# A change to a kernel

A Trainium2 kernel in Tile for eight cores. Each change is traced through the code before it is run; then its result is given, and at the end why.

## The inputs

From the reference program:

~~~python
kernel_name = 'mk_prb_d1_jaxref_r8_3ebd5c'
~~~

The reference program's inputs, by name, type and shape, before any split over the cores:

~~~text
L0_attn_hidden_states: bfloat16 [16, 512, 128]
L0_attn_Wq: bfloat16 [128, 128]
L0_attn_bq: bfloat16 [128]
L0_attn_Wk: bfloat16 [128, 128]
L0_attn_bk: bfloat16 [128]
L0_attn_Wv: bfloat16 [128, 128]
L0_attn_bv: bfloat16 [128]
L0_attn_Wo: bfloat16 [128, 128]
L0_attn_bo: bfloat16 [128]
L0_attn_rel_k: bfloat16 [41, 8]
L0_attn_rel_v: bfloat16 [41, 8]
L0_ffn_g1: bfloat16 [128]
L0_ffn_g2: bfloat16 [128]
L0_ffn_Wq: bfloat16 [128, 128]
L0_ffn_Wkc: bfloat16 [32, 128]
L0_ffn_Wvc: bfloat16 [32, 128]
L0_ffn_Wo: bfloat16 [128, 128]
L0_ffn_Wr: bfloat16 [8, 128]
L0_ffn_expert_bias: bfloat16 [8]
L0_ffn_sW1: bfloat16 [128, 128]
L0_ffn_sW2: bfloat16 [128, 128]
L0_ffn_sW3: bfloat16 [128, 128]
L0_ffn_eW1: bfloat16 [8, 128, 128]
L0_ffn_eW2: bfloat16 [8, 128, 128]
L0_ffn_eW3: bfloat16 [8, 128, 128]
~~~

## The kernel

This version passes the check below. Parts that the changes do not touch are left out, as marked.

~~~python
import numpy as np
import ml_dtypes
import concourse.tile as tile
import concourse.bass as bass
from concourse import mybir
F32 = mybir.dt.float32
F32R = mybir.dt.float32r
BF = mybir.dt.bfloat16
AF = mybir.ActivationFunctionType
OP = mybir.AluOpType
AX = mybir.AxisListType
BIG = 1e30
def input_shard_spec():
    return {"L0_attn_hidden_states": (("core_a", "core_b", "hbm"), None, None)}
def _consts():
    c = {}
    c["ident"] = np.eye(128)
    sel = np.zeros((128, 16, 32)); mr0 = np.zeros((128, 16, 32))
    for o in range(128):
        sel[o, o // 8, o % 8] = 1
        mr0[o, o // 8, 8:24] = 1
    c["sel"] = sel.reshape(128, 512); c["mr0"] = mr0.reshape(128, 512)
# ... lines 23 to 49 left out
    c["mbd"] = mbd.reshape(128, 32); c["seli"] = seli.reshape(128, 128)
    return c
def kernel(tc, ins, outs):
    nc = tc.nc
    V, A, G, T = nc.vector, nc.scalar, nc.gpsimd, nc.tensor
    def full(t):
        return t[tuple(slice(None) for _ in t.shape)]
    A_ = lambda n: full(ins["L0_attn_" + n])
    F_ = lambda n: full(ins["L0_ffn_" + n])
# ... lines 59 to 67 left out
    from contextlib import ExitStack
    RT32 = float(np.sqrt(32.0))
    with ExitStack() as es:
        P1 = es.enter_context(tc.sbuf_pool(name="p1", bufs=1))
        PA = es.enter_context(tc.sbuf_pool(name="pa", bufs=2))
        DP = es.enter_context(tc.tile_pool(name="dp", bufs=1, space=bass.MemoryType.DRAM))
        cur, kept = {}, {}
        def once(pool, shape, dt, name, **k):
            if name not in kept:
                kept[name] = pool.tile(shape, dt, name=name, **k)
            return kept[name]
        def ring(shape, dt=F32, name="S"):
            return cur["ps"].tile(shape, dt, name=name, tag="S", bufs=cur["nS"])
        def misc(shape, dt=F32, name="M"):
            return cur["ps"].tile(shape, dt, name=name, tag="M", bufs=cur["nM"])
        def avb(shape, name):
            return cur["ps"].tile(shape, F32, name=name, tag="AV", bufs=1)
        def mm(out, lhsT, rhs, start, stop=True, **k):
            T.matmul(out, lhsT=lhsT, rhs=rhs, start=start, stop=stop, skip_group_check=True, **k)
        cur.update(ps=es.enter_context(tc.psum_pool(name="ps", bufs=1)), nS=2, nM=3)
        def natural(t, b):
            return t[:, 512 * b:512 * b + 512].rearrange("d (p t) -> d t p", t=4)
        X = P1.tile([128, 8, 128], BF, name="X")
        for b in range(2):
            (nc.scalar if b else nc.sync).dma_start(out=X[:, 4 * b:4 * b + 4, :], in_=x[b].rearrange("(p q) e -> p q e", q=4))
        CF = P1.tile([128, 640], F32, name="CF")
        CB = P1.tile([128, w], BF, name="CB")
        C = {n: CB[:, offs[n][0]:offs[n][0] + offs[n][1]] for n in names}
        ID, IDF, MQ = C["ident"], CF[:, 0:128], CF[:, 128:640]
        def load(ap, shape, name, eng=nc.sync):
            t = P1.tile(shape, BF, name=name)
            eng.dma_start(out=t[:], in_=ap)
            return t
        nc.scalar.dma_start(out=CF[:], in_=cf_d[:, :])
        nc.scalar.dma_start(out=CB[:], in_=cb_d[:, :])
        fWq = load(F_("Wq"), [128, 128], "fWq")
        fWkc = load(F_("Wkc"), [32, 128], "fWkc")
        g12 = P1.tile([128, 2], BF, name="g12")
# ... lines 106 to 111 left out
        cols = P1.tile([128, 4], BF, name="cols")
# ... lines 113 to 120 left out
        bvb = P1.tile([128, 128], BF, name="bvb")
        nc.sync.dma_start(out=bvb[:], in_=A_("bv").partition_broadcast(128))
        rvb = P1.tile([128, 2, 8], BF, name="rvb")
        nc.sync.dma_start(out=rvb[:], in_=bass.AP(rvt, 0, [[0, 128], [320, 2], [1, 8]]))
        aWo = load(A_("Wo"), [128, 128], "aWo")
        bob = P1.tile([128, 128], BF, name="bob")
# ... lines 127 to 129 left out
        ebb = P1.tile([128, 8], BF, name="ebb")
        nc.sync.dma_start(out=ebb[:], in_=F_("expert_bias").partition_broadcast(128))
        Wn = {}
        for n in ("1", "3", "2"):
            t = P1.tile([128, 9, 128], BF, name="Wn" + n)
# ... lines 135 to 137 left out
        Qs = P1.tile([97, 4, 1024], BF, name="Qs", tag="u2")
        Ks = P1.tile([97, 1024], BF, name="Ks")
        wsrc = P1.tile([128, 512], BF, name="wsrc")
        V.memset(wsrc[:], 0.0)
        nc.gpsimd.dma_start(out=Ks[96:97, :], in_=rows_d[:, 0:1024])
        nc.gpsimd.dma_start(out=Qs[96:97, :, :].rearrange("p a b -> p (a b)"), in_=rows_d[:, 1024:5120])
        def warm(n, rhs):
            pj = ring([128, 512])
            for _ in range(n):
                mm(pj[:], wsrc[:, 0:128], rhs, True)
        warm(28, wsrc[:])
        neg = P1.tile([128, 16], F32, name="neg")
        G.memset(neg[:], -0.5)
        wup = P1.tile([128, 1], F32, name="wup")
        A.activation(out=wup[:], in_=neg[:, 0:1], func=AF.Exp)
        zf = P1.tile([128, 128], F32, name="zf")
        G.memset(zf[:], 0.0)
        G.memset(zf[:, 64:96], 1.0)
        VF = P1.tile([128, 2, 8, 128], F32R, name="VF", tag="u1")
        V.tensor_copy(out=VF[:, 0], in_=zf[:].unsqueeze(1).to_broadcast([128, 8, 128]))
        for s in range(4):
            V.tensor_copy(out=VF[:, 1, :, 32 * s:32 * s + 32],
                          in_=(zf[:, 64:96] if s == 3 else zf[:, 0:32]).unsqueeze(1).to_broadcast([128, 8, 32]))
        rkrep = P1.tile([41, 4, 32], BF, name="rkrep")
        TB = P1.tile([128, 4, 70], BF, name="TB")
        rwt = [P1.tile([128, 4, 4, 101], BF, name=f"rw{i}") for i in range(2)]
        NRS = 3
        rst = [P1.tile([128, 16 * 288 + 96], BF, name=f"rs{i}") for i in range(NRS)]
        st = P1.tile([128, 8, 6], F32, name="st")
        mv = P1.tile([128, 8, 2], F32, name="mv")
        vv = P1.tile([128, 2, 2, 4], F32, name="vv")
        nmr = P1.tile([128, 8], F32, name="nmr")
        xnb = P1.tile([128, 8, 128], BF, name="xnb", tag="xnb")
        nx = P1.tile([128, 8, 128], F32, name="nx")
        g12f = P1.tile([128, 2], F32, name="g12f")
        V.tensor_copy(out=g12f[:, 0:1], in_=g12[:, 0:1])
        nh = P1.tile([128, 1024], BF, name="nh")
        nl = P1.tile([128, 1024], BF, name="nl")
        xnT = P1.tile([128, 1024], BF, name="xnT")
        for b in range(2):
# ... lines 178 to 188 left out
            for t in range(4):
                V.tensor_scalar(out=nx[:, 4 * b + t, :], in0=X[:, 4 * b + t, :], scalar1=mv[:, 4 * b + t, 0:1],
                                scalar2=vv[:, b, 1, t:t + 1], op0=OP.subtract, op1=OP.mult)
                T.transpose(ptr[:, t, :], nx[:, 4 * b + t, :], IDF)
            A.activation(out=natural(nh, b), in_=ptr[:], func=AF.Identity, scale=g12f[:, 0:1])
            V.scalar_tensor_tensor(out=natural(nl, b), in0=ptr[:], scalar=g12f[:, 0:1], in1=natural(nh, b), op0=OP.mult, op1=OP.subtract)
        ptw = misc([128, 8, 128], BF)
        T.transpose(ptw[:, 0, :], fWq[:], ID)
        T.transpose(ptw[:, 1, 0:32], fWkc[:], ID[0:32, 0:32])
        T.transpose(ptw[:, 2, 0:32], fWvc[:], ID[0:32, 0:32])
        WqTr = P1.tile([128, 4, 3, 32], BF, name="WqTr")
        WkTr = P1.tile([128, 3, 32], BF, name="WkTr")
        WvfT = P1.tile([128, 32], BF, name="WvfT")
# ... lines 202 to 204 left out
        def fproj(b, h):
            cl = slice(512 * b, 512 * b + 512)
            wt = WkTr[:] if h < 0 else WqTr[:, h]
            dst = Ks[:, cl] if h < 0 else Qs[:, h, cl]
            lo = 32 if h < 0 else 64
            pq = misc([96, 512])
            mm(pq[:], wt.rearrange("p a b -> p (a b)"), nh[:, cl], True, False)
            mm(pq[:], wt.rearrange("p a b -> p (a b)"), nl[:, cl], False)
            A.copy(out=dst[0:96], in_=pq[:])
            V.tensor_tensor(out=dst[lo:lo + 32], in0=pq[lo:lo + 32], in1=dst[lo:lo + 32], op=OP.subtract)
        def fvals(b):
            pv = misc([128, 4, 32])
            for t in range(4):
                cl = slice(512 * b + t * 128, 512 * b + t * 128 + 128)
                mm(pv[:, t, :], nh[:, cl], WvfT[:], t == 0, False)
                mm(pv[:, t, :], nl[:, cl], WvfT[:], False)
            V.tensor_copy(out=VF[:, 0, 4 * b:4 * b + 4, 0:32], in_=pv[:])
            V.tensor_copy(out=VF[:, 1, 4 * b:4 * b + 4, 32:64], in_=pv[:])
# ... lines 223 to 225 left out
        WT = {n: P1.tile([128, 9, 128], BF, name="WT" + n) for n in ("1", "3", "2")}
        WofT = P1.tile([128, 128], F32, name="WofT")
        WrT = P1.tile([128, 8], BF, name="WrT")
        WvT = P1.tile([128, 128], BF, name="WvT")
        WoT = P1.tile([128, 128], BF, name="WoT")
        SELQ = P1.tile([128, 512], BF, name="SELQ")
        D = P1.tile([128, 1], F32, name="D")
        bqk = P1.tile([128, 8], F32, name="bqk")
        WqTx = P1.tile([128, 512], BF, name="WqTx")
        WkTx = P1.tile([128, 512], BF, name="WkTx")
        Qn = P1.tile([128, 2, 4, 512], BF, name="Qn")
        Kn = P1.tile([128, 2, 4, 512], BF, name="Kn")
        MT = P1.tile([128, 128 * 8], BF, name="MT")
        MR = P1.tile([128, 160], BF, name="MR")
        ML = P1.tile([128, 160], BF, name="ML")
        Va = P1.tile([128, 16, 17, 16], BF, name="Va")
        BV = P1.tile([128, 2, 16, 8], F32, name="BV")
        xn = nx
        RS = {}
        def late_memsets():
            with tc.issue_after(pw0.ins):
                late_memsets_()
# ... lines 248 to 262 left out
        def xnt(b):
            ptb = misc([128, 4, 128], BF)
            for t in range(4 * b, 4 * b + 4):
                A.activation(out=xnb[:, t, :], in_=X[:, t, :], func=AF.Identity, scale=vv[:, b, 0, t % 4:t % 4 + 1], bias=nmr[:, t:t + 1])
                T.transpose(ptb[:, t % 4, :], xnb[:, t, :], ID)
            A.copy(out=natural(xnT, b), in_=ptb[:])
        def selw():
            cf = P1.tile([128, 2], F32, name="cf_")
            V.tensor_copy(out=cf[:], in_=cols[:, 2:4])
            V.tensor_tensor(out=D[:], in0=cf[:, 0:1], in1=cf[:, 1:2], op=OP.subtract)
            V.scalar_tensor_tensor(out=SELQ[:], in0=C["mr0"], scalar=D[:], in1=C["sel"], op0=OP.mult, op1=OP.add)
            pwk = misc([128, 512])
            mm(pwk[:], aWk[:], C["sel"], True)
            A.copy(out=WkTx[:], in_=pwk[:])
            pwq = misc([128, 512])
            mm(pwq[:], aWq[:], SELQ[:], True)
            A.copy(out=WqTx[:], in_=pwq[:])
        def selb():
            pb = misc([128, 16])
            for hg in range(4):
                mm(pb[:, hg:hg + 1], SELQ[:, hg * 128:hg * 128 + 128], cols[:, 0:1], hg == 0)
            for hg in range(4):
                mm(pb[:, 4 + hg:5 + hg], C["sel"][:, hg * 128:hg * 128 + 128], cols[:, 1:2], False, False)
                mm(pb[:, 4 + hg:5 + hg], C["sel"][:, hg * 128:hg * 128 + 128], cols[:, 3:4], False)
            V.tensor_copy(out=bqk[:], in_=pb[:, 0:8])
        def qk(b, hg, k):
            pq = misc([128, 512])
            mm(pq[:], (WkTx if k else WqTx)[:, hg * 128:hg * 128 + 128], xnT[:, b * 512:b * 512 + 512], True)
            if k:
                V.scalar_tensor_tensor(out=Kn[:, b, hg, :], in0=pq[:], scalar=bqk[:, 4 + hg:5 + hg], in1=C["ind"], op0=OP.add, op1=OP.add)
            else:
                V.scalar_tensor_tensor(out=Qn[:, b, hg, :], in0=pq[:], scalar=bqk[:, hg:hg + 1], in1=MQ, op0=OP.add, op1=OP.mult)
        def reltabs():
            V.tensor_copy(out=rkrep[:, :, 0:8], in_=rk41[:].unsqueeze(1).to_broadcast([41, 4, 8]))
            pt_ = misc([128, 70])
            mm(pt_[:], rkrep[:].rearrange("p a b -> p (a b)"), C["ohk"][0:41, :], True)
            for g in range(4):
                V.tensor_copy(out=TB[32 * g:32 * g + 32, g, :], in_=pt_[32 * g:32 * g + 32, :])
# ... lines 301 to 303 left out
            ft = P1.tile([128, 4, 8], BF, name="ft")
            V.tensor_copy(out=ft[:], in_=pf_[:])
            fd = DP.tile([512, 8], BF, name="fd")
# ... lines 307 to 311 left out
        def wts1():
            p_ = misc([128, 4, 128], BF)
            T.transpose(p_[:, 0, :], aWv[:], ID)
            T.transpose(p_[:, 1, :], fWo[:], ID)
            T.transpose(p_[:, 2, :], aWo[:], ID)
            T.transpose(p_[:, 3, 0:8], fWr[:], ID[0:8, 0:8])
            V.tensor_copy(out=WvT[:], in_=p_[:, 0, :])
            V.tensor_copy(out=WofT[:], in_=p_[:, 1, :])
# ... lines 320 to 324 left out
        def vals(b):
            pvv = misc([128, 4, 128])
            for t in range(4):
                mm(pvv[:, t, :], xnT[:, (4 * b + t) * 128:(4 * b + t) * 128 + 128], WvT[:], t == 0)
            for v in range(2):
                V.tensor_tensor(out=Va[:, 8 * b + v:8 * b + 8:2, 0:16, 0:8], in0=pvv[:].rearrange("p t (h d) -> p t h d", d=8),
                                in1=BV[:, v].unsqueeze(1).to_broadcast([128, 4, 16, 8]), op=OP.add)
        def near(b, hg, qt):
            u = 4 * b + hg
            rw = rwt[u % 2]
            pr_ = misc([128, 280])
            mm(pr_[:], Qn[:, b, hg, qt * 128:qt * 128 + 128], TB[:].rearrange("p a b -> p (a b)"), True)
            (A.copy if u < 2 else V.tensor_copy)(out=rw[:, qt, :, 0:70], in_=pr_[:].rearrange("p (a b) -> p a b", a=4))
            if qt == 3:
                rd = once(DP, [128, 1616], BF, f"rd{u}")
                nc.sync.dma_start(out=rd[:], in_=rw[:].rearrange("p a b c -> p (a b c)"))
                rs = RS[u] = rst[u % NRS]
                rsv = rs[:, 0:16 * 288].rearrange("p (a c) -> p a c", c=288)
                for i in range(4):
                    src = bass.AP(rd[:].tensor, 32 * i * 1616 + 31, [[1615, 32], [101, 16], [1, 70]])
                    nc.sync.dma_start(out=rsv[32 * i:32 * i + 32, :, 96 + 32 * i + 13:96 + 32 * i + 83], in_=src)
        def moew(n, lo, hi):
            pa = misc([128, 8, 128], BF)
            for e in range(lo, hi):
                T.transpose(pa[:, e - lo, :], Wn[n][:, e, :], ID)
            A.copy(out=WT[n][:, lo:hi, :], in_=pa[:, 0:hi - lo, :])
        from functools import partial as F
        qcs, cms = {}, {}
        cpad = [P1.tile([128, 4, 4, 32], BF, name=f"cpad{i}") for i in range(2)]
        subs = {}
        def sub_a(u, g):
            b, hg = u // 4, u % 4
            if g == 0:
                cms[u] = PA.tile([128, 4, 4], F32, name="cm")
            s = subs[u, g] = misc([128, 4, 96])
            for qt in range(4):
                q0 = qt * 128
                lo = min(max(q0 - 32, 0), 320)
                mm(s[:, qt, :], Qn[32 * g:32 * g + 32, b, hg, q0:q0 + 128], Kn[32 * g:32 * g + 32, b, hg, lo:lo + 192:2], qt == 0, False)
        def sub_b(u, g):
            rs, s = RS[u], subs[u, g]
            for qt in range(4):
                q0 = qt * 128
                lo = min(max(q0 - 32, 0), 320)
                k0, k1 = max(q0 - 32, 0), min(q0 + 160, 512)
                base = (qt * 4 + g) * 288 + 96 + k0 - q0 + 32
                mm(s[:, qt, (k0 - lo) // 2:(k1 - lo) // 2], ID, rs[:, base:base + k1 - k0:2], False)
            V.tensor_reduce(out=cms[u][:, :, g], in_=s[:], axis=AX.X, op=OP.max)
        def set_c(u, off):
            b, hg = u // 4, u % 4
            cp = cpad[u % 2]
            V.tensor_scalar(out=cp[:, :, :, 24], in0=cms[u][:], scalar1=-1.0, scalar2=-off, op0=OP.mult, op1=OP.add)
            pc_ = misc([128, 4, 128])
            for qt in range(4):
                mm(pc_[:, qt, :], cp[:, qt].rearrange("p a b -> p (a b)"), ID, qt == 0)
            qc = qcs[u] = PA.tile([128, 512], BF, name="qc")
            V.tensor_tensor(out=qc[:], in0=pc_[:].rearrange("p a b -> p (a b)"), in1=Qn[:, b, hg, :], op=OP.add)
        pre = [F(fproj, 0, 2), F(fproj, 0, 3), F(xnt, 0), selw, selb, F(qk, 0, 0, 0), late_memsets, reltabs]
        pre += [F(near, 0, 0, qt) for qt in range(4)] + [F(fproj, 1, h) for h in (-1, 0, 1)] + [F(fvals, 1)] + [F(fproj, 1, h) for h in (2, 3)]
        pre += [F(qk, 0, 0, 1), F(qk, 0, 1, 0)] + [F(near, 0, 1, qt) for qt in range(4)] + [F(qk, 0, 1, 1), wts1, F(vals, 0)]
        pre += [F(f, 0, g) for g in range(4) for f in (sub_a, sub_b)] + [F(set_c, 0, 60.0), F(qk, 0, 2, 0), F(qk, 0, 2, 1)]
        class Filler:
            def __init__(self, items, slots):
                self.items, self.n, self.k, self.done = items, slots, 0, 0
            def __call__(self):
                self.k += 1
                upto = min(len(self.items), -(-len(self.items) * self.k // (self.n - 2)))
                while self.done < upto:
                    self.items[self.done]()
                    self.done += 1
        OA = P1.tile([128, 8, 4, 32], F32, name="OA")
        RR = P1.tile([128, 160], F32, name="RR")
        def ffn_out(b, pr, po):
            pe_ = PA.tile([128, 512], F32, name="pe_")
            V.tensor_copy(out=pe_[:], in_=po[:])
            pt3 = misc([128, 4, 128])
            for t in range(4):
                T.transpose(pt3[:, t, :], pe_[:, t:512:4], IDF)
            rl = RR[:, 128 + 16 * b + 8 * pr:136 + 16 * b + 8 * pr].rearrange("p (t h) -> p t h", t=4)
            V.reciprocal(out=rl, in_=pt3[:, :, 64:128:32])
            V.tensor_tensor(out=OA[:, 4 * b:4 * b + 4, 2 * pr:2 * pr + 2, :],
                            in0=pt3[:, :, 0:64].rearrange("p t (h d) -> p t h d", h=2),
                            in1=rl.unsqueeze(3).to_broadcast([128, 4, 2, 32]), op=OP.mult)
        fill = Filler(pre, 16)
        for b in range(2):
            for pr in range(2):
                po = avb([128, 512], "po")
                for kt in range(4):
                    s = ring([128, 2, 512])
                    for j in range(2):
                        h = 2 * pr + j
                        mm(s[:, j, :], Ks[:, b * 512 + kt * 128:b * 512 + kt * 128 + 128], Qs[:, h, b * 512:b * 512 + 512], True)
                    p = PA.tile([128, 2, 512], F32R, name="pfx", tag="pt", bufs=6)
                    A.activation(out=p[:], in_=s[:], func=AF.Exp, scale=1.0 / RT32)
                    for j in range(2):
                        mm(po[:], VF[:, j, b * 4 + kt, :], p[:, j, :], kt == 0 and j == 0, kt == 3 and j == 1)
                    fill()
                ffn_out(b, pr, po)
        X2 = OA[:].rearrange("p t h d -> p t (h d)")
        ss = P1.tile([128, 2, 8], F32, name="ss")
        junk = P1.tile([128, 128], F32, name="junk")
        lg = P1.tile([128, 8, 8], F32, name="lg")
        tk = P1.tile([128, 8, 8], F32, name="tk")
        CBR = {}
        OTs = {}
        def res_a(b):
            po2 = misc([128, 4, 128])
            for t in range(4):
                T.transpose(po2[:, t, :], OA[:, 4 * b + t].rearrange("p h d -> p (h d)"), IDF)
            OT = PA.tile([128, 4, 128], F32, name="OT", tag="pe_")
            A.copy(out=OT[:], in_=po2[:])
            OTs[b] = OT
        def res_b(b):
            OT = OTs[b]
# ... lines 439 to 452 left out
        def res2_a(b):
            cl = slice(512 * b, 512 * b + 512)
            pt2 = misc([128, 4, 128])
            for t in range(4):
                T.transpose(pt2[:, t, :], nx[:, 4 * b + t, :], IDF)
            p2 = pt2[:].rearrange("p a b -> p (a b)")
            A.activation(out=nh[:, cl], in_=p2, func=AF.Identity, scale=g12f[:, 1:2])
            V.scalar_tensor_tensor(out=nl[:, cl], in0=p2, scalar=g12f[:, 1:2], in1=nh[:, cl], op0=OP.mult, op1=OP.subtract)
        def res2_b(b):
            pl = misc([128, 4, 8])
            for t in range(4):
                tok = slice(512 * b + 128 * t, 512 * b + 128 * t + 128)
                mm(pl[:, t, :], nh[:, tok], WrT[:], t == 0, False)
                mm(pl[:, t, :], nl[:, tok], WrT[:], False)
            V.tensor_tensor(out=lg[:, 4 * b:4 * b + 4, :], in0=pl[:], in1=ebb[:].unsqueeze(1).to_broadcast([128, 4, 8]), op=OP.add)
            for t in range(4 * b, 4 * b + 4):
                V.max(out=tk[:, t, :], in_=lg[:, t, :])
        rts = {}
        def route_a():
# ... lines 472 to 474 left out
            V.tensor_tensor(out=rt[:, 0], in0=lg[:], in1=t1b, op=OP.subtract)
            A.activation(out=rt[:, 1], in_=rt[:, 0], func=AF.Exp)
            rz = once(P1, [128, 6, 8], F32, "rz")
            V.tensor_tensor(out=rz[:, 1, :].unsqueeze(2), in0=tk[:, :, 1:2], in1=tk[:, :, 0:1], op=OP.subtract)
            A.activation(out=rz[:, 1, :], in_=rz[:, 1, :], func=AF.Exp)
            V.tensor_reduce(out=rz[:, 0, :], in_=rt[:, 1], axis=AX.X, op=OP.add)
            V.reciprocal(out=rz[:, 0, :], in_=rz[:, 0, :])
            V.scalar_tensor_tensor(out=rz[:, 1, :], in0=rz[:, 1, :], scalar=-1.0, in1=rz[:, 0, :], op0=OP.add, op1=OP.mult)
            A.activation(out=rz[:, 1, :], in_=rz[:, 1, :], func=AF.Exp)
            V.tensor_scalar(out=rz[:, 2, :], in0=rz[:, 1, :], scalar1=1.0, scalar2=None, op0=OP.add)
            V.reciprocal(out=rz[:, 2, :], in_=rz[:, 2, :])
# ... lines 486 to 494 left out
        def route_b():
            cmb = rts["cmb"]
            pc = misc([64, 128], BF)
            T.transpose(pc[:], cmb[:], ID)
            cmT = once(P1, [64, 128], BF, "cmT")
            V.tensor_copy(out=cmT[:], in_=pc[:])
            cd = once(DP, [64, 128], BF, "cd")
            nc.sync.dma_start(out=cd[:], in_=cmT[:])
            for b in range(2):
                cbr = once(P1, [128, 8, 512], BF, f"CBR{b}", tag=f"u{b + 1}")
                nc.sync.dma_start(out=cbr[:], in_=cd[:].rearrange("(e t) q -> e (t q)", e=8)[:, b * 512:b * 512 + 512].partition_broadcast(128))
                CBR[b] = cbr
        def xbias():
            G.tensor_tensor(out=X2[:], in0=X2[:], in1=X[:], op=OP.add)
            G.tensor_tensor(out=X2[:], in0=X2[:], in1=bob[:].unsqueeze(1).to_broadcast([128, 8, 128]), op=OP.add)
        ob = P1.tile([128, 8, 128], BF, name="ob", tag="xnb")
        PD = P1.tile([128, 4, 16, 168], BF, name="PD")
        xes, ats = {}, {}
        def unit(u, plan, delay=False):
            b, hg = u // 4, u % 4
            qc, rs = qcs[u], RS[u]
            xt = avb([128, 512], "xt")
            def av(kt, pt):
                n1 = 128 * (kt + 1)
                for v, q0, q1 in ((1, 0, n1), (0, n1, 512)):
                    for g in range(4):
                        h = 4 * hg + g
                        if q1 > q0:
                            mm(xt[32 * g:32 * g + 32, q0:q1], Va[:, 2 * (4 * b + kt) + v, h:h + 2, :].rearrange("p a b -> p (a b)"),
                               pt[:, g, q0:q1], kt == 0 and v == 1, False, tile_position=(0, 32 * g))
            def hot():
                for g in range(4):
                    mm(xt[32 * g:32 * g + 32, :], wsrc[:, 0:32], wsrc[:], False, False, tile_position=(0, 32 * g))
            def keep(kt, pt):
                q0 = max(0, kt * 128 - 20)
                q1 = min(512, kt * 128 + 148)
                G.tensor_copy(out=PD[:, kt, 4 * hg:4 * hg + 4, q0 - kt * 128 + 20:q1 - kt * 128 + 20], in_=pt[:, :, q0:q1])
            prev, pts = None, []
            for kt in range(4):
                pl = plan[kt]
                pt = PA.tile([128, 4, 512], BF, name="pt", tag="pt", bufs=6)
                for f in pl.get("R", []):
                    f()
                ss_ = [ring([128, 2, 512]) for _ in range(2)]
                for g in range(4):
                    mm(ss_[g // 2][:, g % 2, :], Kn[32 * g:32 * g + 32, b, hg, kt * 128:kt * 128 + 128], qc[32 * g:32 * g + 32, :], True, False)
                for gp in range(2):
                    s = ss_[gp]
                    for j in range(2):
                        g = 2 * gp + j
                        def rel(qt, c, q0, q1):
                            base = (qt * 4 + g) * 288 + 96 + c
                            mm(s[:, j, qt * 128 + q0:qt * 128 + q1], rs[:, base:base + 128], ID[:, q0:q1], False)
                        rel(kt, 32, 0, 128)
                        if kt < 3:
                            rel(kt + 1, -96, 0, 32)
                        if kt > 0:
                            rel(kt - 1, 160, 108, 128)
                    A.activation(out=pt[:, 2 * gp:2 * gp + 2, :], in_=s[:], func=AF.Exp)
                if not delay:
                    keep(kt, pt)
                for f in pl.get("F", []):
                    f()
                if prev is not None:
                    av(*prev)
                for f in pl.get("C", []):
                    f()
                prev = (kt, pt)
                pts.append(prev)
            if delay:
                for p in pts:
                    keep(*p)
            last = prev
            def finish():
                av(*last)
                if hg == 0:
                    xes[b] = PA.tile([128, 4, 512], BF, name="xe")
                V.tensor_copy(out=xes[b][:, hg, :], in_=xt[:])
            return finish
        def tail(b, qt):
            st_ = {}
            t_ = 4 * b + qt
            def band():
                bd = misc([128, 16, 32])
                first = [True] * 4
                sets = [(qt, 20 + 4 * (8 * i + jj), i, jj, MT, 124 - 4 * (8 * i + jj)) for jj in range(8) for i in range(4)]
                l = [(qt - 1, 148 + 4 * jj, 0, jj, ML, 124 - 4 * jj - 108) for jj in range(0, 5)] if qt > 0 else []
                r = [(qt + 1, 4 * (jj - 3), 3, jj, MR, 124 - 4 * (24 + jj)) for jj in range(3, 8)] if qt < 3 else []
                for k in range(5):
                    sets += l[k:k + 1] + r[k:k + 1]
                for kt, col, i, jj, mt, s0 in sets:
                    mm(bd[32 * i:32 * i + 32, :, 4 * jj:4 * jj + 4], mt[:, 8 * s0:8 * s0 + 32], PD[:, kt, :, col:col + 4],
                       first[i], False, tile_position=(0, 32 * i))
                    first[i] = False
                u4 = st_["u4"] = PA.tile([128, 16, 32], BF, name="u4", tag="u4", bufs=4)
                V.tensor_tensor(out=u4[:], in0=bd[:], in1=C["mbd"].unsqueeze(1).to_broadcast([128, 16, 32]), op=OP.mult)
            def comp():
                u4 = st_["u4"]
                xc = misc([128, 4, 128])
                for i in range(4):
                    for g in range(4):
                        mm(xc[32 * g:32 * g + 32, :, 32 * i:32 * i + 32], C["seli"][:, 32 * i:32 * i + 32],
                           u4[:, g:16:4, :], i == 0, False, tile_position=(0, 32 * g))
                xf = st_["xf"] = PA.tile([128, 4, 128], BF, name="xf")
                V.tensor_tensor(out=xf[:], in0=xc[:], in1=xes[b][:, :, qt * 128:qt * 128 + 128], op=OP.add)
            def norm():
                xf = st_["xf"]
                pn = misc([128, 16, 32], BF)
                for hg in range(4):
                    T.transpose(pn[:, 4 * hg:4 * hg + 4, :].rearrange("p a b -> p (a b)"), xf[:, hg, :], ID)
                ra = RR[:, 16 * t_:16 * t_ + 16]
                V.reciprocal(out=ra, in_=pn[:, :, 8])
                an = st_["an"] = PA.tile([128, 16, 8], BF, name="an")
                V.tensor_tensor(out=an[:], in0=pn[:, :, 0:8], in1=ra.unsqueeze(2).to_broadcast([128, 16, 8]), op=OP.mult)
            def back():
                pa_ = misc([128, 128], BF)
                T.transpose(pa_[:], st_["an"][:].rearrange("p a b -> p (a b)"), ID)
                if qt == 0:
                    ats[b] = PA.tile([128, 512], BF, name="aT")
                (A.copy if b else V.tensor_copy)(out=ats[b][:, 128 * qt:128 * qt + 128], in_=pa_[:])
            def wo():
                pw_ = misc([128, 128])
                mm(pw_[:], ats[b][:, qt:512:4], WoT[:], True)
                V.tensor_tensor(out=X2[:, t_, :], in0=pw_[:], in1=X2[:, t_, :], op=OP.add)
            return [band, comp, norm, back, wo]
        def mix(*lists):
            keyed = [((i + 0.5) / len(l), k, f) for k, l in enumerate(lists) for i, f in enumerate(l)]
            return [f for _, _, f in sorted(keyed, key=lambda t: (t[0], t[1]))]
        def gather(lo, hi, pool, tag):
            n = (hi - lo) * 128
            every = pool.tile([128, 8, n], BF, name="every", tag=tag, **({"bufs": 6} if tag == "pt" else {}))
            with tc.collective(replica_groups=[list(range(8))], shared_outs=[every[:]], sems=1) as cc:
                (recv,) = cc.sems
                cc.remote_dma_broadcast_einops(every[:], ob[:, lo:hi, :].rearrange("p t e -> p (t e)"), remote_sem=recv,
                                               repeat="R p f -> S p R f")
                cc.wait_inc(recv, 16, acquire=[every[:]])
            b, q = lo // 4, lo % 4
            dst = full(outs[0]).rearrange("(r b) (p q) e -> b p r (q e)", b=2, q=4)[b][:, :, q * 128:q * 128 + n]
            for k, eng in ((0, nc.sync), (1, nc.scalar if hi == 8 else nc.sync)):
                eng.dma_start(out=dst[:, 4 * k:4 * k + 4, :], in_=every[:, 4 * k:4 * k + 4, :])
        t0 = [tail(0, qt) for qt in range(4)]
        extra = {0: {1: [F(res_a, 0)], 2: [F(res_b, 0)], 3: [F(xnt, 1)]},
                 1: {0: [F(res_a, 1)], 1: [F(res_b, 1), xbias], 2: [F(vals, 1)], 3: [F(res2_a, 0)]},
# ... lines 638 to 644 left out
        with tc.manual_schedule(engines={mybir.EngineType.PE}):
            for u in range(8):
# ... lines 647 to 654 left out
                if u < 7:
# ... lines 656 to 658 left out
                    plan[3]["F"] += [F(set_c, u + 1, 60.0)]
                for k, fs in extra.get(u, {}).items():
                    plan[k]["F"] += fs
                if u < 5:
                    plan[3]["F"] += [F(qk, (u + 3) // 4, (u + 3) % 4, 0), F(qk, (u + 3) // 4, (u + 3) % 4, 1)]
                fin = unit(u, plan, u == 4)
            fin()
        for n in ("1", "3", "2"):
            moew(n, 8, 9)
        def moe(pieces, items, deep=False):
            groups = ((8,), (0, 1), (2, 3), (4, 5), (6, 7))
            units = [(p, es) for p in pieces for es in groups]
            fill = Filler(items, len(units) + 1)
            pms, pend = {}, []
            def down(p, es, h):
                b, t0_ = p
                if es == groups[0]:
                    pms[p] = avb([128, 2, 128], "pm") if t0_ == 0 else misc([128, 2, 128])
                pm = pms[p]
                for j, e in enumerate(es):
                    for t in range(2):
                        mm(pm[:, t, :], h[:, j, t * 128:t * 128 + 128], WT["2"][:, e, :], e == 8 and t == 0, e == 7)
                if es == groups[-1]:
                    V.tensor_tensor(out=ob[:, 4 * b + t0_:4 * b + t0_ + 2, :], in0=pm[:], in1=X2[:, 4 * b + t0_:4 * b + t0_ + 2, :], op=OP.add)
            for k, (p, es) in enumerate(units):
                b, t0_ = p
                n = len(es)
                tok = slice(b * 512 + t0_ * 128, b * 512 + t0_ * 128 + 256)
                if deep and k % 3 == 2:
                    a_, b_ = misc([128, 2, 256]), misc([128, 2, 256])
                    a_, b_ = a_[:, 0:n], b_[:, 0:n]
                else:
                    ab = ring([128, 2, 2, 256])
                    a_, b_ = ab[:, 0, 0:n], ab[:, 1, 0:n]
                for j, e in enumerate(es):
                    mm(a_[:, j, :], WT["1"][:, e, :], nh[:, tok], j == 0)
                for j, e in enumerate(es):
                    mm(b_[:, j, :], WT["3"][:, e, :], nh[:, tok], j == 0)
                hm = PA.tile([128, 4, 2, 256], BF, name="hm", tag="pt", bufs=6)
                sa, h = hm[:, 0, 0:n], hm[:, 1, 0:n]
                A.activation(out=sa, in_=a_, func=AF.Silu)
                if n == 2 and (not deep or es in ((0, 1), (4, 5))):
                    A.copy(out=hm[:, 3], in_=b_)
                    b_ = hm[:, 3]
                V.tensor_tensor(out=h, in0=b_, in1=sa, op=OP.mult)
                if n == 2:
                    h2 = hm[:, 2]
                    (G if not deep and es == (0, 1) else V).tensor_tensor(
                        out=h2, in0=h, in1=CBR[b][:, es[0]:es[0] + 2, t0_ * 128:t0_ * 128 + 256], op=OP.mult)
                    h = h2
                pend.append((p, es, h))
                fill()
                if len(pend) > 2 + deep:
                    down(*pend.pop(0))
            for x in pend:
                down(*x)
        def exact_ffn(b, pr):
            cl = slice(512 * b, 512 * b + 512)
            V.memset(Ks[96:97, cl], 1.0)
            VX = PA.tile([128, 2, 4, 128], F32R, name="VX", tag="pt", bufs=6)
            QX = PA.tile([97, 4, 512], BF, name="QX", tag="pt", bufs=6)
            V.tensor_copy(out=VX[:, 0], in_=zf[:].unsqueeze(1).to_broadcast([128, 4, 128]))
            for s in range(4):
                V.tensor_copy(out=VX[:, 1, :, 32 * s:32 * s + 32],
                              in_=(zf[:, 64:96] if s == 3 else zf[:, 0:32]).unsqueeze(1).to_broadcast([128, 4, 32]))
            pv = misc([128, 4, 32])
            for t in range(4):
                c2 = slice(512 * b + t * 128, 512 * b + t * 128 + 128)
                mm(pv[:, t, :], nh[:, c2], WvfT[:], t == 0, False)
                mm(pv[:, t, :], nl[:, c2], WvfT[:], False)
            V.tensor_copy(out=VX[:, 0, :, 0:32], in_=pv[:])
            V.tensor_copy(out=VX[:, 1, :, 32:64], in_=pv[:])
            cp = cpad[0]
            for j in range(2):
                pq = misc([96, 512])
                wt = WqTr[:, 2 * pr + j].rearrange("p a b -> p (a b)")
                mm(pq[:], wt, nh[:, cl], True, False)
                mm(pq[:], wt, nl[:, cl], False)
                A.copy(out=QX[0:96, j, :], in_=pq[:])
                V.tensor_tensor(out=QX[64:96, j, :], in0=pq[64:96], in1=QX[64:96, j, :], op=OP.subtract)
                pc_ = misc([97, 4, 128])
                for t in range(4):
                    s = misc([128, 512])
                    mm(s[:], QX[0:96, j, 128 * t:128 * t + 128], Ks[0:96, cl], True)
                    mx = PA.tile([128, 1], F32, name="mx")
                    V.tensor_reduce(out=mx[:], in_=s[:], axis=AX.X, op=OP.max)
                    V.tensor_scalar(out=cp[:, t, 3, 24:25], in0=mx[:], scalar1=-1.0, scalar2=None, op0=OP.mult)
                    mm(pc_[:, t, :], cp[:, t].rearrange("p a b -> p (a b)")[:, 24:121], ID, t == 0)
                V.tensor_copy(out=QX[96:97, j, :], in_=pc_[96:97].rearrange("p a b -> p (a b)"))
            po = avb([128, 512], "po")
            for kt in range(4):
                s = ring([128, 2, 512])
                for j in range(2):
                    mm(s[:, j, :], Ks[:, b * 512 + kt * 128:b * 512 + kt * 128 + 128], QX[:, j, :], True)
                p = PA.tile([128, 2, 512], F32R, name="pfx", tag="pt", bufs=6)
                A.activation(out=p[:], in_=s[:], func=AF.Exp, scale=1.0 / RT32)
                for j in range(2):
                    mm(po[:], VX[:, j, kt, :], p[:, j, :], kt == 0 and j == 0, kt == 3 and j == 1)
            ffn_out(b, pr, po)
        def exact_c(u):
            b, hg = u // 4, u % 4
            for qt in range(4):
                near(b, hg, qt)
            rs = RS[u]
            cms[u] = PA.tile([128, 4, 4], F32, name="cm")
            for qt in range(4):
                for g in range(4):
                    s = misc([128, 512])
                    q0 = qt * 128
                    k0, k1 = max(q0 - 32, 0), min(q0 + 160, 512)
                    base = (qt * 4 + g) * 288 + 96 + k0 - q0 + 32
                    mm(s[:], Qn[32 * g:32 * g + 32, b, hg, q0:q0 + 128], Kn[32 * g:32 * g + 32, b, hg, :], True, False)
                    mm(s[:, k0:k1], ID, rs[:, base:base + k1 - k0], False)
                    V.tensor_reduce(out=cms[u][:, qt, g:g + 1], in_=s[:], axis=AX.X, op=OP.max)
            set_c(u, 0.0)
        def exact():
            for b in range(2):
                cl = slice(512 * b, 512 * b + 512)
                ptr = misc([128, 4, 128])
                for t in range(4):
                    V.tensor_scalar(out=nx[:, 4 * b + t, :], in0=X[:, 4 * b + t, :], scalar1=mv[:, 4 * b + t, 0:1],
                                    scalar2=vv[:, b, 1, t:t + 1], op0=OP.subtract, op1=OP.mult)
                    T.transpose(ptr[:, t, :], nx[:, 4 * b + t, :], IDF)
                A.activation(out=natural(nh, b), in_=ptr[:], func=AF.Identity, scale=g12f[:, 0:1])
                V.scalar_tensor_tensor(out=natural(nl, b), in0=ptr[:], scalar=g12f[:, 0:1], in1=natural(nh, b), op0=OP.mult, op1=OP.subtract)
            for i in range(2):
                V.memset(cpad[i][:], 0.0)
            for b in range(2):
                for pr in range(2):
                    exact_ffn(b, pr)
            V.memset(cpad[0][:], 0.0)
            for t in range(8):
                V.tensor_scalar(out=xn[:, t, :], in0=X[:, t, :], scalar1=mv[:, t, 0:1], scalar2=vv[:, t // 4, 0, t % 4:t % 4 + 1],
                                op0=OP.subtract, op1=OP.mult)
            for b in range(2):
                res_a(b)
                res_b(b)
            xbias()
            for b in range(2):
                res2_a(b)
                res2_b(b)
            route_a()
            route_b()
            for u in range(8):
                exact_c(u)
                unit(u, [{}] * 4)()
                if u % 4 == 3:
                    for fs in zip(*[tail(u // 4, qt) for qt in range(4)]):
                        for f in fs:
                            f()
            moe([(0, 0), (0, 2)], [])
        def unsafe():
            ok = P1.tile([128, 160], F32, name="ok")
            cnt = P1.tile([128, 1], F32, name="cnt")
            V.tensor_scalar(out=ok[:], in0=RR[:], scalar1=1e-35, scalar2=None, op0=OP.is_gt)
            V.scalar_tensor_tensor(out=ok[:], in0=RR[:], scalar=1e28, in1=ok[:], op0=OP.is_lt, op1=OP.mult, accum_out=cnt[:])
            pk = misc([1, 1])
            mm(pk[:], cnt[:], zf[:, 64:65], True)
            flag = P1.tile([1, 1], mybir.dt.int32, name="flag")
            V.tensor_scalar(out=flag[:], in0=pk[:], scalar1=-1.0, scalar2=160.0 * 128, op0=OP.mult, op1=OP.add)
            return nc.values_load(flag[0:1, 0:1], min_val=0, max_val=160 * 128)
        tails = [tail(1, qt) for qt in range(4)]
        with tc.manual_schedule(engines={mybir.EngineType.PE}):
            moe([(0, 0), (0, 2)], mix(tails[0], tails[1], tails[2], tails[3]))
        with tc.If(unsafe() > 0, preferred_fallthrough_block=False):
            exact()
        gather(0, 4, P1, "u1")
        with tc.manual_schedule(engines={mybir.EngineType.PE}):
            moe([(1, 0), (1, 2)], [], True)
        gather(4, 6, PA, "pt")
        gather(6, 8, PA, "pt")
~~~

## The check

Each version is built for the chip and then run in the instruction-level simulator with its race detector on. The run must end, and the outputs must be finite and agree with the reference within bounds. A version can fail by a data race, a semaphore race, a deadlock, NaN or inf, wrong values, a read of memory that it has not written, or a refusal by the build. The simulator fills memory that was never written with NaN and refuses most reads of bytes that still belong to an earlier tile. Tile gives a tile its slot at its first write; tiles of one tag take their slots in the order in which the code first writes them, while other ready work may be reordered; a deadlock over slots is found when the kernel is built. The race detector takes semaphore waits and drains, with what follows from them, as order. Queue order serves between TensorE's matmuls and transposes, except in the row-tile case below; on another engine it does not order a compute instruction's write after an earlier compute instruction's read, whatever the distance. It also counts as data races, when nothing orders them, two engines on one PSUM bank and 32-partition quadrant, reads included; two matmuls from different row tiles of one tiling mode into one bank and quadrant; and two Pool instructions in which different Q7 cores both read or both write the same 16 partitions, the cores being counted from each operand's start partition. A wait on an engine's compute instruction covers its earlier compute instructions. Most reads of SBUF or PSUM bytes last written under another tensor's name are refused, padding included.

## Change 1, to the kernel above

~~~diff
--- before.py
+++ after.py
@@ -84,7 +84,7 @@
             return cur["ps"].tile(shape, F32, name=name, tag="AV", bufs=1)
         def mm(out, lhsT, rhs, start, stop=True, **k):
             T.matmul(out, lhsT=lhsT, rhs=rhs, start=start, stop=stop, skip_group_check=True, **k)
-        cur.update(ps=es.enter_context(tc.psum_pool(name="ps", bufs=1)), nS=2, nM=3)
+        cur.update(ps=es.enter_context(tc.psum_pool(name="ps", bufs=1)), nS=5, nM=2)
         def natural(t, b):
             return t[:, 512 * b:512 * b + 512].rearrange("d (p t) -> d t p", t=4)
         X = P1.tile([128, 8, 128], BF, name="X")
@@ -410,12 +410,12 @@
             for pr in range(2):
                 po = avb([128, 512], "po")
                 for kt in range(4):
-                    s = ring([128, 2, 512])
+                    p = PA.tile([128, 2, 512], F32R, name="pfx", tag="pt", bufs=6)
                     for j in range(2):
                         h = 2 * pr + j
-                        mm(s[:, j, :], Ks[:, b * 512 + kt * 128:b * 512 + kt * 128 + 128], Qs[:, h, b * 512:b * 512 + 512], True)
-                    p = PA.tile([128, 2, 512], F32R, name="pfx", tag="pt", bufs=6)
-                    A.activation(out=p[:], in_=s[:], func=AF.Exp, scale=1.0 / RT32)
+                        s = ring([128, 512])
+                        mm(s[:], Ks[:, b * 512 + kt * 128:b * 512 + kt * 128 + 128], Qs[:, h, b * 512:b * 512 + 512], True)
+                        A.activation(out=p[:, j, :], in_=s[:], func=AF.Exp, scale=1.0 / RT32)
                     for j in range(2):
                         mm(po[:], VF[:, j, b * 4 + kt, :], p[:, j, :], kt == 0 and j == 0, kt == 3 and j == 1)
                     fill()
@@ -535,22 +535,20 @@
                 pt = PA.tile([128, 4, 512], BF, name="pt", tag="pt", bufs=6)
                 for f in pl.get("R", []):
                     f()
-                ss_ = [ring([128, 2, 512]) for _ in range(2)]
+                ss_ = [ring([128, 512]) for _ in range(4)]
                 for g in range(4):
-                    mm(ss_[g // 2][:, g % 2, :], Kn[32 * g:32 * g + 32, b, hg, kt * 128:kt * 128 + 128], qc[32 * g:32 * g + 32, :], True, False)
-                for gp in range(2):
-                    s = ss_[gp]
-                    for j in range(2):
-                        g = 2 * gp + j
-                        def rel(qt, c, q0, q1):
-                            base = (qt * 4 + g) * 288 + 96 + c
-                            mm(s[:, j, qt * 128 + q0:qt * 128 + q1], rs[:, base:base + 128], ID[:, q0:q1], False)
-                        rel(kt, 32, 0, 128)
-                        if kt < 3:
-                            rel(kt + 1, -96, 0, 32)
-                        if kt > 0:
-                            rel(kt - 1, 160, 108, 128)
-                    A.activation(out=pt[:, 2 * gp:2 * gp + 2, :], in_=s[:], func=AF.Exp)
+                    mm(ss_[g][:], Kn[32 * g:32 * g + 32, b, hg, kt * 128:kt * 128 + 128], qc[32 * g:32 * g + 32, :], True, False)
+                for g in range(4):
+                    s = ss_[g]
+                    def rel(qt, c, q0, q1):
+                        base = (qt * 4 + g) * 288 + 96 + c
+                        mm(s[:, qt * 128 + q0:qt * 128 + q1], rs[:, base:base + 128], ID[:, q0:q1], False)
+                    rel(kt, 32, 0, 128)
+                    if kt < 3:
+                        rel(kt + 1, -96, 0, 32)
+                    if kt > 0:
+                        rel(kt - 1, 160, 108, 128)
+                    A.activation(out=pt[:, g, :], in_=s[:], func=AF.Exp)
                 if not delay:
                     keep(kt, pt)
                 for f in pl.get("F", []):
@@ -617,9 +615,9 @@
                 mm(pw_[:], ats[b][:, qt:512:4], WoT[:], True)
                 V.tensor_tensor(out=X2[:, t_, :], in0=pw_[:], in1=X2[:, t_, :], op=OP.add)
             return [band, comp, norm, back, wo]
-        def mix(*lists):
-            keyed = [((i + 0.5) / len(l), k, f) for k, l in enumerate(lists) for i, f in enumerate(l)]
-            return [f for _, _, f in sorted(keyed, key=lambda t: (t[0], t[1]))]
+        def skew(tails):
+            keyed = sorted((i + qt if i < 4 else 8, qt, i) for qt in range(4) for i in range(5))
+            return [tails[qt][i] for _, qt, i in keyed]
         def gather(lo, hi, pool, tag):
             n = (hi - lo) * 128
             every = pool.tile([128, 8, n], BF, name="every", tag=tag, **({"bufs": 6} if tag == "pt" else {}))
@@ -673,7 +671,7 @@
             def down(p, es, h):
                 b, t0_ = p
                 if es == groups[0]:
-                    pms[p] = avb([128, 2, 128], "pm") if t0_ == 0 else misc([128, 2, 128])
+                    pms[p] = misc([128, 2, 128]) if deep and t0_ else avb([128, 2, 128], "pm")
                 pm = pms[p]
                 for j, e in enumerate(es):
                     for t in range(2):
@@ -684,12 +682,7 @@
                 b, t0_ = p
                 n = len(es)
                 tok = slice(b * 512 + t0_ * 128, b * 512 + t0_ * 128 + 256)
-                if deep and k % 3 == 2:
-                    a_, b_ = misc([128, 2, 256]), misc([128, 2, 256])
-                    a_, b_ = a_[:, 0:n], b_[:, 0:n]
-                else:
-                    ab = ring([128, 2, 2, 256])
-                    a_, b_ = ab[:, 0, 0:n], ab[:, 1, 0:n]
+                a_, b_ = ring([128, 2, 256])[:, 0:n], ring([128, 2, 256])[:, 0:n]
                 for j, e in enumerate(es):
                     mm(a_[:, j, :], WT["1"][:, e, :], nh[:, tok], j == 0)
                 for j, e in enumerate(es):
@@ -747,11 +740,11 @@
                 V.tensor_copy(out=QX[96:97, j, :], in_=pc_[96:97].rearrange("p a b -> p (a b)"))
             po = avb([128, 512], "po")
             for kt in range(4):
-                s = ring([128, 2, 512])
+                p = PA.tile([128, 2, 512], F32R, name="pfx", tag="pt", bufs=6)
                 for j in range(2):
-                    mm(s[:, j, :], Ks[:, b * 512 + kt * 128:b * 512 + kt * 128 + 128], QX[:, j, :], True)
-                p = PA.tile([128, 2, 512], F32R, name="pfx", tag="pt", bufs=6)
-                A.activation(out=p[:], in_=s[:], func=AF.Exp, scale=1.0 / RT32)
+                    s = ring([128, 512])
+                    mm(s[:], Ks[:, b * 512 + kt * 128:b * 512 + kt * 128 + 128], QX[:, j, :], True)
+                    A.activation(out=p[:, j, :], in_=s[:], func=AF.Exp, scale=1.0 / RT32)
                 for j in range(2):
                     mm(po[:], VX[:, j, kt, :], p[:, j, :], kt == 0 and j == 0, kt == 3 and j == 1)
             ffn_out(b, pr, po)
@@ -819,7 +812,7 @@
             return nc.values_load(flag[0:1, 0:1], min_val=0, max_val=160 * 128)
         tails = [tail(1, qt) for qt in range(4)]
         with tc.manual_schedule(engines={mybir.EngineType.PE}):
-            moe([(0, 0), (0, 2)], mix(tails[0], tails[1], tails[2], tails[3]))
+            moe([(0, 0), (0, 2)], skew(tails))
         with tc.If(unsafe() > 0, preferred_fallthrough_block=False):
             exact()
         gather(0, 4, P1, "u1")
~~~

### Trace

1. The hunks, in order.
 - Pool line: `nS=2, nM=3` becomes `nS=5, nM=2`. Tag "S" gets five slots, tag "M" two; "AV" stays at one.
 - FFN loop: `p` is obtained earlier. `s` becomes one `ring([128, 512])` per j, with one Exp per half of `p`.
 - `unit`: `ss_` becomes four one-bank tiles, one per g, with one Exp per g into `pt[:, g, :]`.
 - `mix` is replaced by `skew(tails)`, a new order for the band/comp/norm/back/wo steps.
 - `down`: `pm` comes from "AV" except in the deep second piece, which uses "M".
 - moe units: `a_` and `b_` are two ring tiles of [128, 2, 256].
 - `exact_ffn`: same split as the FFN loop.
 - Last call: `skew(tails)`.

2. PSUM space. Every printed ring tile is now at most 512 fp32 columns: `[128, 512]` is 2048 bytes and `[128, 2, 256]` is 2048 bytes. Tag S takes 5 banks, M takes 2 (`[128, 8, 128]` BF is 2048 bytes) and AV takes 1. The total is 8, the number of banks the Trainium skill gives for PSUM. It fits.

3. FFN loop. For kt=0, j=0: `mm(s[:], ...)` fills one bank with start True, and Exp reads it into `p[:, 0, :]`; j=1 does the same in the next slot. Then `mm(po[:], VF[:, j, ...], p[:, j, :], ...)` reads both halves, each written under the name `p`. Does obtaining `p` earlier change its slot? The slot comes at the first write, the j=0 Exp, so no. kt=3 closes with stop at j=1. The last trip is regular.

4. `unit`. Four ring tiles are live together, and five slots exist. At kt=0 slots 0 to 3 are written by g=0..3. At kt=1 g=0 takes the free one, and g=1 waits for an earlier Exp, which needs nothing later. Row tiles: the operands at partitions 32g use different row groups, so can two of them meet in one bank? Each `ss_[g]` is its own bank, and a bank changes hands only after its Exp has read it. The `rel` matmuls keep start False after the bank's start True, so they accumulate. `pt` is filled for all g before `keep` and `av` read it.

5. moe. `ring([128, 2, 256])[:, 0:n]` for n=1 is [128, 1, 256], and for n=2 [128, 2, 256]. `mm(a_[:, j, :], ..., j == 0)` clears the bits of its own bank once, then j=1 overwrites fresh columns. Two ring tiles per unit out of five leave room for the next unit.
 Non-deep `pm`: both pieces use the single AV slot. `pend` is FIFO, so `down((0,0), (6,7))`, whose tensor_tensor reads `pm`, precedes `down((0,2), (8,))`. The second `pm` waits for that read, and nothing in between needs AV, since the tails use only `misc`. Closed by the FIFO. In the deep call the second piece holds one M slot and `items` is empty.

6. `skew`. Keys: 0 gives (qt0, band); 1 gives comp0, band1; 2 gives norm0, comp1, band2; 3 gives back0, norm1, comp2, band3; 4 gives back1, norm2, comp3; 5 gives back2, norm3; 6 gives back3; 8 gives the four wo. `back0` creates `ats[b]` before the other backs, and `wo` reads `ats[b][:, qt:512:4]` after all four. norm0 precedes comp1, so at most one `xf` awaits its norm whenever the next is written. Two M slots suffice here.

7. Other holders of M. `exact_ffn` keeps `pc_` while `s` turns over. First writes run s0, pc_, s1, s2, s3. pc_ holds one slot and each s is released after its tensor_reduce; pq for j=1 takes the slot s3 leaves. That works with two. `exact_c` uses one s at a time. `sub_a` holds a tile until `sub_b`; in `pre` they are adjacent, while the plan lines for later units are left out and cannot be judged. The layout of `t0` is left out too.

8. Who else runs tails? `exact()` does, and the diff does not touch it: `for fs in zip(*[tail(u // 4, qt) for qt in range(4)]): for f in fs: f()`. zip gives all four bands, then all four comps, then all four norms, backs and wos. Is that order safe with M=2?
 - Bands: bd0..bd3 each end in a u4, and `u4` has `bufs=4`. No holding.
 - Comps: `xf` is `PA.tile([128, 4, 128], BF, name="xf")` with no bufs argument; PA has `bufs=2`. xc0 → xf slot 0, and its M slot is freed. xc1 → xf slot 1, freed.
 - xc2 fills an M slot. Its reader is the tensor_tensor that writes xf2, which needs xf0 released. xf0's readers are the four transposes of norm0.
 - xc3 takes the other M slot. Its reader writes xf3, which needs xf1 released by norm1.
 - norm0: `pn = misc([128, 16, 32], BF)` is the next M tile. Both M slots are held by xc2 and xc3.

9. The cycle: pn0 waits for xc2 or xc3 to be released; xc2's release waits for xf2's write; that waits for xf0's release; that waits for the transposes into pn0. Can a reordering save it? `exact()` is outside `manual_schedule`, but tiles of one tag are first written in code order, so pn0 cannot take its slot before xc2 and xc3. No schedule breaks the cycle.

10. Check against the earlier count. With M=3, pn0 takes the third slot, norm0's transposes free xf0, xf2 is written and xc2 is freed. The old `mix` gave the same comps-then-norms order, so three slots were just enough there also. A second cycle of the same form follows in the zip order: `an` has two PA slots, an2 needs back0's transpose into `pa_`, and pn2 and pn3 hold both M slots.

11. Does the runtime condition hide it? `tc.If(unsafe() > 0)` only chooses at run time; the body is traced and scheduled at the build, where slots are given out. The flag's value makes no difference.

12. Weighing. Banks, accumulation flags, AV reuse and the skewed order all hold on the printed lines. The fallback's tails order with two M slots and two xf slots is a certain circular wait at u=3 inside `exact()`, met while the kernel is built and ahead of any run. The forecast is a deadlock.

Verdict before the run: it deadlocks (chance of passing: 4 in 100).

### Result

The version deadlocked.

~~~text
concourse.bass_interp.DeadlockException: Deadlock detected!
Tile xf_4949 (needed by I-4950, InstTensorTensor from kernel.py::597) is waiting for a slot of tag 'xf' (without tag= or offset=, a tile's tag is its name) of pool 'pa' (bufs=2); all of that tag's slots are held by xf_4911, xf_4930.
Tile M_4970 (needed by I-4971, InstMatmult from kernel.py::602) is waiting for a slot of tag 'M' (without tag= or offset=, a tile's tag is its name) of pool 'ps' (bufs=2); all of that tag's slots are held by M_4932, M_4951.
If the tiles on a line above must be live at the same time, raise bufs= for their tag or give some of them another tag.
Core 0, ins I-4969, InstTensorTensor from kernel.py::597 deadlocked waiting for instruction I-4950, InstTensorTensor from kernel.py::597 to start in instruction I-4969
Core 0, ins I-4972, InstMatmult from kernel.py::602 deadlocked waiting for instruction I-4971, InstMatmult from kernel.py::602 to start in instruction I-4972
Core 0, ins I-4973, InstMatmult from kernel.py::602 deadlocked waiting for instruction I-4971, InstMatmult from kernel.py::602 to start in instruction I-4973
Core 0, ins I-4975, InstReciprocal from kernel.py::604 deadlocked waiting for instruction I-4974, InstMatmult from kernel.py::602 to complete in instruction I-4975
Core 0, ins I-4975, InstReciprocal from kernel.py::604 deadlocked waiting for instruction I-4971, InstMatmult from kernel.py::602 to complete in instruction I-4975
Core 0, ins I-4975, InstReciprocal from kernel.py::604 deadlocked waiting for instruction I-4972, InstMatm
~~~

## Trying a fix

Steps 8 and 9 found it: xf_4911 and xf_4930 are xf0 and xf1, M_4932 and M_4951 are xc2 and xc3, xf_4949 is xf2, and M_4970 is norm0's pn. The fallback's zip order needs the order of skew, which also avoids step 10's an cycle.

~~~diff
--- before.py
+++ after.py
@@ -797,7 +797,6 @@
                 unit(u, [{}] * 4)()
                 if u % 4 == 3:
-                    for fs in zip(*[tail(u // 4, qt) for qt in range(4)]):
-                        for f in fs:
-                            f()
+                    for f in skew([tail(u // 4, qt) for qt in range(4)]):
+                        f()
             moe([(0, 0), (0, 2)], [])
         def unsafe():
~~~

In skew norm0 precedes comp1 and norm1 precedes comp2, so xf never needs a third slot; back0 precedes norm2, so an stays within two. Four u4 tiles fit, back0 creates ats[b] first, and every wo follows back3. No tile or byte is added. The remaining risk is a second fault behind the build's stop, in the fallback's left-out lines or in a race of the one-bank layout. The printed lines show none, so a pass is likely. Chance of passing: 87 in 100.

The patched version passed the check.

The patched version passed, so the single hunk breaks the slot cycle and the build went on to the end; it was not run on a chip. The result does not say whether the run took the fallback arm, so the pass shows that the arm can be scheduled, not that its numbers were checked. The patch cures the fault: norm0 is now ordered ahead of the comps that would take its M slot. It gives up only the zip order of the fallback's stages, and keeps every line of the change. The printed code shows no other place to mend.

## Why change 1 failed

The deciding rule is Tile's: tiles of one tag are first written in code order, so `pn` cannot take an M slot ahead of the third and fourth `xc`, and each of these keeps its slot until its reader gets an `xf` slot. It bites because `xf` has no `bufs` of its own and gets the two slots of pool `PA`, while the change leaves tag M only two. Before the change the zip loop was the same, and the third M slot took `pn`.

On a chip. The build stops while the instructions are being ordered, so no program exists and nothing reaches a chip.

The trace in hindsight. The forecast was right. Steps 8 and 9 decided it, and both hold.

Step 10's second cycle over `an` and `pa_` was not run, since the build stopped at the first. By the code it would hold under zip order with two M slots. The patched version does not have it, because `skew` puts back 0 before norm 1.

Step 11's answer about the condition holds: the arm under `tc.If` is scheduled at the build, before the flag has any value. Step 7 left the plan lines and the layout of `t0` open because they are left out; the patched version shows that two M slots serve them.

To carry over. When a change lowers the slot count of a shared tag and reorders one caller to suit, check every other caller of the same stages, a fallback arm included. Count the tiles held at once in each tag until the stage that frees them.
